# A change to a kernel

A Trainium2 kernel in raw Bass. Each change is traced through the code before it is run; then its result is given, and at the end why.

## The inputs

The reference program's inputs, by name, type and shape:

~~~text
x: float32 [8, 128, 128, 128]
L0_conv_f: float32 [12]
L1_conv_a1: float32 [1, 128, 64, 2]
L1_conv_b1: float32 [64, 128, 32, 2]
L1_conv_c1: float32 [32, 64, 32, 2]
L1_conv_d1: float32 [32, 64, 1, 2]
L1_conv_a2: float32 [1, 128, 64, 2]
L1_conv_b2: float32 [64, 128, 32, 2]
L1_conv_c2: float32 [32, 64, 32, 2]
L1_conv_d2: float32 [32, 64, 1, 2]
~~~

## The kernel

This version passes the check below. Parts that the changes do not touch are left out, as marked.

~~~python
from contextlib import ExitStack
import concourse.bass as bass
from concourse import mybir
F32 = mybir.dt.float32
F16 = mybir.dt.float16
AX = mybir.AxisListType
ALU = mybir.AluOpType
ACT = mybir.ActivationFunctionType
B, C, H, W = 8, 128, 128, 128
TAPS = 12
UPS = 2 * H + TAPS - 2
TAIL = UPS - 2 * 128
IMGS = 4
QUADS = C // IMGS
NQ = B * QUADS
# ... lines 16 to 19 left out
TR = IMGS * TAIL
# ... lines 21 to 24 left out
X_SCALE = 128.0
UNITS6 = 16
HALF = 4
SLOTS = 2 * HALF
UNIT_PAIR = (0, 1, 2) * 5 + (1,)
AUX = 3
YQ = 16
APP1_AT, OUT_AT, APP0_AT = (3, 3, 5, 5), (7, 7, 9, 9), (11, 11, 14, 14)
ON_PE = bass.OrderedEngineSet([mybir.EngineType.PE])
# ... lines 34 to 37 left out
def carry(eng, carried):
    eng.sem_inc(carried, 1)
def phase1(nc, x, ut_d, dt_d, dtail_d, mask_d, dfth_d, dftw_d, ones_d, x1, spec):
    with ExitStack() as ctx:
        def sb(name, shape, dt_=F32):
            return ctx.enter_context(nc.sbuf_tensor(name, shape, dt_))
        def sem(name):
            return ctx.enter_context(nc.semaphore(name))
        ring = ctx.enter_context(nc.psum_tensor("ring1", [128, 4, 2, 512], F32))
        ut = sb("ut", [128, UPS])
        dt = sb("dt", [128, LO + H - HI0])
        dtail = sb("dtail", [TR, IMGS * TLN + TLN])
        mask = sb("mask", [TR, IMGS, TAIL])
        dfth = sb("dfth", [128, 128])
        dftw = sb("dftw", [128, 2, 128])
        ones = sb("ones", [128, 128])
        xb = sb("xb", [128, SLOTS, IMGS, W])
        x1b = sb("x1b", [128, SLOTS, IMGS, W])
        g = sb("g", [128, 2, IMGS, W])
        uth = sb("uth", [128, 2, UPS], F16)
        dth = sb("dth", [128, 2, LO + H - HI0], F16)
        dtailh = sb("dtailh", [TR, 2, IMGS * TLN + TLN], F16)
        A = sb("A", [128, 2, 2, IMGS, UPS], F16)
        At = sb("At", [128, 2, 2, IMGS, TAIL], F16)
        Y = sb("Y", [128, 2, 2, IMGS, 2, UPS], F16)
        Yb = sb("Yb", [128, 2, 2, 2, IMGS, TAIL], F16)
        L = sb("L", [128, 2, 2, UPS])
        Lt = sb("Lt", [TR, UPS])
        Yf = sb("Yf", [128, IMGS, 2, UPS])
        Yt = sb("Yt", [TR, 2, 2, UPS], F16)
        Ytf = sb("Ytf", [TR, 2, UPS])
        Yc = sb("Yc", [TR, 2, 2, IMGS, TAIL], F16)
        Z = sb("Z", [128, 2, 2, 2, IMGS, H], F16)
        Zt = sb("Zt", [TR, 2, 2, H], F16)
        fm = sb("fm", [128, 6])
# ... lines 73 to 79 stand in the diff
        tot = sb("tot", [128, HALF, 2])
        sq = sb("sq", [128, HALF])
        var = sb("var", [128, HALF])
        std = sb("std", [128, HALF])
        rstd = sb("rstd", [128, 2, HALF])
        nmr = sb("nmr", [128, 2, HALF])
        st2 = sb("st2", [128, QUADS, 2, 3])
        sm2 = sb("sm2", [128, 2, QUADS, 2])
        mvx = sb("mvx", [128, 2, QUADS, IMGS])
        tt2 = sb("tt2", [128, 5])
        rs2 = sb("rs2", [128, 3])
        c_ld = sem("c_ld")
# ... lines 92 to 98 stand in the diff
        e_ah, e_al, e_at = sem("e_ah"), sem("e_al"), sem("e_at")
        e_l, e_lt = sem("e_l"), sem("e_lt")
        e_yf, e_yha, e_yhp, e_yl = sem("e_yf"), sem("e_yha"), sem("e_yhp"), sem("e_yl")
        e_ytf, e_yth, e_ytl, e_yb, e_yc = [sem(n) for n in ("e_ytf", "e_yth", "e_ytl", "e_yb", "e_yc")]
        e_zh, e_zl, e_zth, e_ztl = sem("e_zh"), sem("e_zl"), sem("e_zth"), sem("e_ztl")
        e_x1, e_g, e_p6, e_s6 = sem("e_x1"), sem("e_g"), sem("e_p6"), sem("e_s6")
        k_f, k_bn, k_sm, k_mv, k_tot, k_m2, k_var, k_sd, k_rs, k_nm = [sem(n) for n in (
            "k_f", "k_bn", "k_sm", "k_mv", "k_tot", "k_m2", "k_var", "k_sd", "k_rs", "k_nm")]
        b_bn, b_sm, b_x, b_tot, b_m2, b_dif, b_var, b_sd, b_rs, b_dc = [sem(n) for n in (
            "b_bn", "b_sm", "b_x", "b_tot", "b_m2", "b_dif", "b_var", "b_sd", "b_rs", "b_dc")]
        carried = [sem(f"carried_{n}") for n in ("pool", "dve")]
        x_v = x.rearrange("b c h w -> h (b c) w")
        ld_consts = ((ut, ut_d), (dt, dt_d), (dtail, dtail_d), (mask, mask_d), (dfth, dfth_d), (dftw, dftw_d),
                     (ones, ones_d))
        def pair_of(k, u):
            return (9 * k + u) % 4
        def steps(eng, first, body, last, drain, hinted=False):
            def loop(end):
                if hinted:
                    return nc.Fori(0, end, engines=ON_PE, hint_back_edge=True)
                return eng.Fori(0, end)
            first()
            with loop(B - 1) as b:
# ... lines 122 to 124 left out
            with loop(3) as i:
                body(4 * (B - 1) + i, lambda k: 8 * i + 3 + k, None)
# ... lines 127 to 130 left out
        def _(sp):
            def load(p, slot):
                sp.dma_start(xb[:, 2 * slot:2 * slot + 2].rearrange("p q i w -> p (q i) w"),
                             x_v[:, bass.ds(8 * p, 8), :]).then_inc(x_ld[slot], 16)
            def store(h, par):
                sp.wait_ge(e_x1, 4 * h + 4)
# ... lines 137 to 153 stand in the diff
                for dst, src in ld_consts:
                    sp.dma_start(dst[:], src).then_inc(c_ld, 16)
                load(2, 2)
                load(3, 3)
            def body(t, jq, s6):
                for i in range(4):
                    sp.wait_ge(e_x1, 8 * t + 2 + 2 * i)
# ... lines 161 to 163 left out
                if s6 is not None:
                    store_spectra(s6)
            def drain():
                store(63, 1)
# ... lines 168 to 174 stand in the diff
            def ground(q, k, half):
                if k % HALF == 0:
                    pool.wait_ge(k_nm, half + 1)
                wait(pool, p_s1, 2 * (q - 1))
                carry(pool, carried[0])
                pool.tensor_scalar(g[:, k % 2].rearrange("p i w -> p (i w)"),
                                   xb[:, k % SLOTS].rearrange("p i w -> p (i w)"),
                                   rstd[:, k // HALF % 2, k % HALF:k % HALF + 1],
                                   nmr[:, k // HALF % 2, k % HALF:k % HALF + 1],
                                   ALU.mult, ALU.add).then_inc(g_ok, 1)
            def step(q, k, half=None):
                e = k % 2
                def high(m):
                    pool.wait_ge(e_yf, 4 * q + m + 1)
                    carry(pool, carried[0])
                    pool.tensor_copy(Y[:, e, 0, m], Yf[:, m]).then_inc(e_yhp, 1)
                def low(m):
                    if m % 2:
                        pool.wait_ge(e_yha, 2 * q + m // 2 + 1)
                    else:
                        pool.wait_ge(e_yhp, 2 * q + m // 2 + 1)
                    pool.tensor_tensor(Y[:, e, 1, m], Yf[:, m], Y[:, e, 0, m], ALU.subtract).then_inc(e_yl, 1)
# ... lines 197 to 208 stand in the diff
                ground(0, 0, 0)
                ground(1, 1, 0)
                for q in range(4):
                    step(q, q, (q + 2) // HALF)
            def body(t, jq, s6):
                for k in range(8):
                    step(8 * t + 4 + k, k + 4, 2 * t + (6 + k) // HALF)
            def last():
                for k in range(4):
                    step(252 + k, k + 4, 63 if k < 2 else None)
            steps(pool, first, body, last, lambda: None)
        @block.tensor
        def _(pe):
            def pairs(out, data, const, start=False, stop=False):
                for n, (v, c) in enumerate(((0, 0), (0, 1), (1, 0))):
                    mm = pe.matmul(out, data(v), const(c), start=(start and n == 0), stop=(stop and n == 2),
                                   skip_group_check=True)
                return mm
            def up_rows(q, k, n, pr):
                for m in range(2):
                    mm = pe.matmul(ring[:, pr, m, 0:UPS], g[:, k % 2, 2 * n + m, :], ut[:], start=True, stop=True)
                mm.then_inc(p_s1, 1)
            def up_cols(k, m, pr):
                for t in range(2):
                    mm = pairs(ring[:, pr, t, 0:UPS], lambda v: A[:, k % 2, v, m, 128 * t:128 * t + 128],
                               lambda v: uth[:, v, :], start=True, stop=True)
                mm.then_inc(p_s2, 1)
            def down_rows(q, o, pr):
                for m in range(IMGS):
# ... lines 238 to 244 left out
                for wt in range(2):
                    bank = ring[:, pr, wt, :]
                    mm = pairs(bank.rearrange("p (i h) -> p i h", i=IMGS)[:, :, TL0:H],
                               lambda v: Yt[:, o, v, 128 * wt:128 * wt + 128],
                               lambda v: dtailh[:, v, 0:IMGS * TLN], stop=True)
                mm.then_inc(p_s3, 1)
            def tails(e, o, pr, up, down):
                if down:
# ... lines 253 to 256 left out
                    mm = pairs(zt[:, TL0:H], lambda v: Yc[:, o, v].rearrange("p i t -> p (i t)"),
                               lambda v: dtailh[:, v, IMGS * TLN:], stop=True)
                if up:
                    mm = pairs(ring[0:TR, pr, 1, 0:UPS], lambda v: At[:, e, v].rearrange("p i t -> p (i t)"),
                               lambda v: uth[:, v, :], start=True, stop=True)
                if up or down:
                    mm.then_inc(p_tl, 1)
            def down_cols(o, pr):
                bank = ring[:, pr, 0, :]
                for m in range(IMGS):
                    for t, (lo, hi) in enumerate(((0, LO), (HI0, W))):
                        pairs(bank[:, 128 * m + lo:128 * m + hi], lambda v: Z[:, o, v, t, m, :],
# ... lines 269 to 277 stand in the diff
                    if after is not None:
                        pe.wait_ge(e_s6, UNITS6 * after + 13)
                    up_cols(k, 0, pr[0])
                    wait(pe, e_yf, 4 * q)
                    if after is not None:
                        pe.wait_ge(e_s6, UNITS6 * after + 14)
                    up_cols(k, 1, pr[1])
                if up:
                    pe.wait_ge(e_al, 2 * q + 2)
                else:
                    pe.wait_ge(e_ytf, NQ)
                    pe.wait_ge(e_ztl, NQ - 1)
# ... lines 290 to 310 stand in the diff
                if up:
                    pe.wait_ge(e_at, q + 1)
                tails(e, o, pr[3], up, down)
                if nxt:
                    pe.wait_ge(g_ok, q + 2)
                    pe.wait_ge(e_yf, 4 * q + 1)
                    up_rows(q + 1, k + 1, 0, pr[4])
                if up:
                    pe.wait_ge(e_yf, 4 * q + 2)
                    up_cols(k, 2, pr[5])
                    if down:
                        pe.wait_ge(e_zl, q)
                    up_cols(k, 3, pr[6])
                if nxt:
# ... lines 325 to 358 stand in the diff
                                  start=True, stop=True)
                        mm = pe.matmul(ring[:, pr, 1, 128 * n:128 * n + 128], G[:, 64 + s, :],
                                       dftw[:, 0 if s == 0 else 1, :], start=True, stop=True)
                    mm.then_inc(p_s6, 1)
            def first():
                pe.wait_ge(c_ld, 16 * len(ld_consts))
                pe.wait_ge(c_up, 1)
                pe.wait_ge(k_mv, 1)
                pe.matmul(ring[:, 0, 1, 400:400 + 2 * HALF], ones[:], mv[:].rearrange("p q s -> p (q s)"),
                          start=True, stop=True).then_inc(p_st, 1)
                pe.wait_ge(g_ok, 1)
# ... lines 370 to 380 stand in the diff
            def last():
                for k in range(4):
                    step(252 + k, k + 4, nxt=k < 3)
            def drain():
                step(NQ, 0, up=False, nxt=False)
                step(NQ + 1, 1, up=False, nxt=False, down=False, batch=B - 1)
                pe.wait_ge(b_tot, B)
                spectra(B - 1, None)
            steps(pe, first, body, last, drain, hinted=True)
        @block.scalar
        def _(act):
            def root(h):
                act.wait_ge(k_var, h + 1)
                act.activation(std[:], var[:], ACT.Sqrt).then_inc(k_sd, 1)
# ... lines 395 to 401 stand in the diff
                    act.wait_ge(p_s2, 4 * q + m + 1)
                    wait(act, e_yf, 4 * q + m - 1)
                    act.activation(L[:, m % 2], ring[:, pr[u], :, 0:UPS], ACT.Copy, scale=SLOPE).then_inc(e_l, 1)
                def high(m):
                    act.wait_ge(e_yf, 4 * q + m + 1)
                    act.activation(Y[:, e, 0, m], Yf[:, m], ACT.Copy).then_inc(e_yha, 1)
                if up:
                    sloped(0, 0)
# ... lines 410 to 415 stand in the diff
                        act.activation(Yb[:, o, :, t], Y[:, o, :, :, t, 256:UPS], ACT.Copy).then_inc(e_yb, 1)
                    act.wait_ge(p_s3, q)
                    act.activation(Z[:, o, 0].rearrange("p t i h -> p t (i h)"), ring[:, pr[2]], ACT.Copy
                                   ).then_inc(e_zh, 1)
                if up:
                    high(1)
                if up:
                    act.wait_ge(p_tl, q + 1)
                    wait(act, e_ytf, q)
                    act.activation(Lt[:], ring[0:TR, pr[3], 1, 0:UPS], ACT.Copy, scale=SLOPE).then_inc(e_lt, 1)
                if down:
                    act.wait_ge(p_tl, q + 1)
                    act.activation(Zt[:, o, 0, :], ring[0:TR, pr[3], 0, 0:H], ACT.Copy).then_inc(e_zth, 1)
                if nxt:
                    a_high(q + 1, k + 1, 0, pr[4])
# ... lines 431 to 452 stand in the diff
                    act.wait_ge(p_s6, UNITS6 * b + j + 1)
                    if j >= 2:
                        act.wait_ge(e_s6, UNITS6 * b + j - 1)
                    act.activation(psb[:, j % 2, :], ring[:, pair_of(5, 9 + j), 0, :], ACT.Copy,
                                   scale=rs2[:, 0:1]).then_inc(e_p6, 1)
            def first():
                root(0)
# ... lines 460 to 470 stand in the diff
            def last():
                for k in range(4):
                    step(252 + k, k + 4, nxt=k < 3, j5=26 + k)
            def drain():
                step(NQ, 0, up=False, nxt=False, j5=30)
                step(NQ + 1, 1, up=False, nxt=False, down=False, j5=31, batch=B - 1)
                spectra(B - 1)
            steps(act, first, body, last, drain)
        @block.vector
        def _(dve):
            def x_stats(loads, par, part):
                dve.wait_ge(x_ld[2 * par + part], 16 * loads)
                carry(dve, carried[1])
                for n in (2 * part, 2 * part + 1):
                    dve.bn_stats(st[:, n].rearrange("p v s -> p (v s)"),
                                 xb[:, par * HALF + n].rearrange("p i w -> p (i w)")).then_inc(k_bn, 1)
            def x_sums(h):
                dve.wait_ge(k_bn, 4 * h + 4)
                wait(dve, p_st, h)
                carry(dve, carried[1])
                dve.tensor_tensor(mv[:, :, 0], st[:, :, 0, 1], st[:, :, 1, 1], ALU.add)
                dve.tensor_tensor(sm[:, 0], st[:, :, :, 1], st[:, :, :, 1], ALU.mult).then_inc(k_sm, 1)
                dve.wait_ge(k_sm, 2 * h + 1)
                dve.scalar_tensor_tensor(out=sm[:, 1], in0=st[:, :, :, 2], scalar=1.0 / 256, in1=sm[:, 0],
                                         op0=ALU.mult, op1=ALU.add).then_inc(k_sm, 1)
                dve.wait_ge(k_sm, 2 * h + 2)
                dve.tensor_tensor(mv[:, :, 1], sm[:, 1, :, 0], sm[:, 1, :, 1], ALU.add).then_inc(k_mv, 1)
            def stats_copy(h, pr):
                dve.wait_ge(p_st, h + 1)
                carry(dve, carried[1])
                dve.tensor_scalar(tot[:].rearrange("p q s -> p (q s)"), ring[:, pr, 1, 400:400 + 2 * HALF], 0.5, None,
                                  ALU.mult).then_inc(k_tot, 1)
            def stats_var(h):
                dve.wait_ge(k_tot, h + 1)
                dve.tensor_tensor(sq[:], tot[:, :, 0], tot[:, :, 0], ALU.mult).then_inc(k_m2, 1)
                dve.wait_ge(k_m2, 2 * h + 1)
                dve.tensor_tensor(var[:], tot[:, :, 1], sq[:], ALU.subtract).then_inc(k_m2, 1)
                dve.wait_ge(k_m2, 2 * h + 2)
                dve.tensor_scalar(var[:], var[:], 0.0, EPS, ALU.max, ALU.add).then_inc(k_var, 1)
            def stats_out(h, par):
                dve.wait_ge(k_sd, h + 1)
                if not isinstance(h, int) or h >= 2:
                    dve.wait_ge(g_ok, 4 * (h - 1))
                dve.reciprocal(rstd[:, par, :], std[:]).then_inc(k_rs, 1)
                dve.wait_ge(k_rs, h + 1)
                dve.scalar_tensor_tensor(out=nmr[:, par, :], in0=tot[:, :, 0], scalar=-1.0, in1=rstd[:, par, :],
                                         op0=ALU.mult, op1=ALU.mult).then_inc(k_nm, 1)
            def batch_in(b):
                dve.wait_ge(b_bn, QUADS * (b + 1))
                wait(dve, p_st2, b)
                carry(dve, carried[1])
                wide = [128, QUADS, IMGS]
                dve.tensor_tensor(mvx[:, 0], st2[:, :, 0, 1:2].to_broadcast(wide), st2[:, :, 1, 1:2].to_broadcast(wide),
                                  ALU.add)
                dve.tensor_tensor(sm2[:, 0], st2[:, :, :, 1], st2[:, :, :, 1], ALU.mult).then_inc(b_sm, 1)
                dve.wait_ge(b_sm, 2 * b + 1)
                dve.scalar_tensor_tensor(out=sm2[:, 1], in0=st2[:, :, :, 2], scalar=1.0 / 256, in1=sm2[:, 0],
                                         op0=ALU.mult, op1=ALU.add).then_inc(b_sm, 1)
                dve.wait_ge(b_sm, 2 * b + 2)
                dve.tensor_tensor(mvx[:, 1], sm2[:, 1, :, 0:1].to_broadcast(wide), sm2[:, 1, :, 1:2].to_broadcast(wide),
                                  ALU.add).then_inc(b_x, 1)
            def batch_out(b, pr):
                dve.wait_ge(p_st2, b + 1)
                carry(dve, carried[1])
                dve.tensor_scalar(tt2[:, 0:2], ring[:, pr, 1, 500:502], 0.5, None, ALU.mult).then_inc(b_tot, 1)
                dve.wait_ge(b_tot, b + 1)
                dve.tensor_tensor(tt2[:, 2:3], tt2[:, 0:1], tt2[:, 0:1], ALU.mult).then_inc(b_m2, 1)
                dve.wait_ge(b_m2, b + 1)
                dve.tensor_tensor(tt2[:, 3:4], tt2[:, 1:2], tt2[:, 2:3], ALU.subtract).then_inc(b_dif, 1)
                dve.wait_ge(b_dif, b + 1)
                dve.tensor_scalar(tt2[:, 3:4], tt2[:, 3:4], 0.0, EPS, ALU.max, ALU.add).then_inc(b_var, 1)
                dve.wait_ge(b_sd, b + 1)
                dve.reciprocal(rs2[:, 0:1], tt2[:, 4:5]).then_inc(b_rs, 1)
                dve.wait_ge(b_rs, b + 1)
                dve.tensor_scalar(rs2[:, 1:2], rs2[:, 0:1], -1.0, None, ALU.mult)
                dve.scalar_tensor_tensor(out=rs2[:, 2:3], in0=tt2[:, 0:1], scalar=-float(H * W),
                                         in1=rs2[:, 0:1], op0=ALU.mult, op1=ALU.mult).then_inc(b_dc, 1)
                dve.wait_ge(b_dc, b + 1)
            def a_low(q, k, n, pr):
                dve.wait_ge(e_ah, 2 * q + n + 1)
                dve.tensor_tensor(A[:, k % 2, 1, 2 * n:2 * n + 2, :], ring[:, pr, :, 0:UPS],
                                  A[:, k % 2, 0, 2 * n:2 * n + 2, :], ALU.subtract).then_inc(e_al, 1)
            def y_tail(o, q):
                dve.wait_ge(e_ytl, q)
                wide = [TR, 2, IMGS, TAIL]
                dve.tensor_tensor(Yc[:, o], Yt[:, o, :, 256:UPS].unsqueeze(2).to_broadcast(wide),
                                  mask[:].unsqueeze(1).to_broadcast(wide), ALU.mult).then_inc(e_yc, 1)
            def step(q, k, up=True, nxt=True, down=True, rows=True, j5=None, half=None, loads=1, stored=None,
# ... lines 559 to 564 stand in the diff
                    dve.tensor_tensor(Yf[:, m], ring[:, pr[u], :, 0:UPS], L[:, m % 2], ALU.max).then_inc(e_yf, 1)
                if up:
                    yf(0, 0)
# ... lines 568 to 580 stand in the diff
                                      Z[:, o, 0].rearrange("p t i h -> p t (i h)"), ALU.subtract).then_inc(e_zl, 1)
                    dve.wait_ge(e_zth, q)
                    dve.tensor_tensor(Zt[:, o, 1, :], ring[0:TR, pr[3], 0, 0:H], Zt[:, o, 0, :],
                                      ALU.subtract).then_inc(e_ztl, 1)
                if up:
                    dve.wait_ge(e_lt, q + 1)
# ... lines 587 to 612 stand in the diff
                    if stored is not None:
                        dve.wait_ge(x1_st[stored[0]], 16 * stored[1] + 16)
# ... lines 615 to 623 stand in the diff
                    n0 = 1 if j == 0 else 0
                    if j == 0:
# ... lines 626 to 634 stand in the diff
                dve.wait_ge(c_ld, 16 * len(ld_consts))
                dve.tensor_reduce(fm[:, 0:1], ut[:], AX.X, ALU.max)
                dve.tensor_reduce(fm[:, 1:2], ut[:], AX.X, ALU.min).then_inc(k_f, 1)
# ... lines 638 to 657 left out
                x_stats(1, 0, 0)
                x_stats(1, 0, 1)
                x_sums(0)
                stats_copy(0, 0)
                stats_var(0)
                stats_out(0, 0)
                a_low(0, 0, 0, pair_of(-1, 4))
                a_low(0, 0, 1, pair_of(-1, 7))
                for q in range(4):
                    step(q, q, down=q >= 1, rows=q >= 2, j5=q - 2, half=1)
            def body(t, jq, s6):
                for k in range(8):
                    j5 = jq(k) - 1 if s6 is None else (jq(k) - 1) % QUADS
                    step(8 * t + 4 + k, k + 4, j5=j5, half=2 * t + 2 + k // HALF, loads=t + 2,
                         stored=(1 - k // HALF, t + k // HALF) if k % HALF == 1 else None, batch=s6 if k == 5 else None)
                    if k == 5 and s6 is not None:
                        spectra(s6)
            def last():
                for k in range(4):
                    step(252 + k, k + 4, nxt=k < 3, j5=26 + k, stored=(1, 31) if k == 1 else None)
            def drain():
                step(NQ, 0, up=False, nxt=False, j5=30)
                step(NQ + 1, 1, up=False, nxt=False, down=False, j5=31, batch=B - 1)
                spectra(B - 1)
# ... lines 682 to 684 left out
        def sb(name, shape, dt=F32):
            return ctx.enter_context(nc.sbuf_tensor(name, shape, dt))
# ... lines 687 to 693 left out
def factors(nc, bst_d, cst_d, dst_d, am_d, alt_d, b_hi, b_lo, w_hi, w_lo, am):
    with ExitStack() as ctx:
        def sb(name, shape, dt=F32):
            return ctx.enter_context(nc.sbuf_tensor(name, shape, dt))
        def sem(name):
            return ctx.enter_context(nc.semaphore(name))
        ps = ctx.enter_context(nc.psum_tensor("ps_w", [128, 8, 512], F32))
# ... lines 701 to 731 left out
        def _(pe):
            pe.wait_ge(f_neg, 1)
            for u in range(16):
# ... lines 735 to 738 left out
                for n in range(8):
                    mm = pe.matmul(ps[:, u % 8, 64 * n:64 * n + 64], cst[r, 8 * (u % 8) + n, :], dst[r, :],
                                   start=True, stop=True)
                mm.then_inc(f_wp, 1)
        @block.gpsimd
        def _(pool):
            pool.wait_ge(f_ext, 1)
            pool.partition_all_reduce(top[:], ext[:], 128, bass.bass_isa.ReduceOp.absmax).then_inc(f_top, 1)
        @block.scalar
        def _(act):
            act.wait_ge(f_sc, 1)
            for z in range(2):
                act.activation(b_hi[:, z], stage[:, z], ACT.Copy, scale=inv[:, 0:1]).then_inc(f_hi, 1)
        @block.vector
        def _(dve):
# ... lines 754 to 783 left out
            dve.tensor_scalar(back[:], mag[:, 0:1], mag[:, 1:2], X_SCALE, ALU.mult, ALU.mult).then_inc(k[4], 1)
# ... lines 785 to 806 left out
def modes(nc, spec, b_hi, b_lo, w_hi, w_lo, am, fd):
    with ExitStack() as ctx:
        def sb(name, shape, dt=F32):
            return ctx.enter_context(nc.sbuf_tensor(name, shape, dt))
        def sem(name):
            return ctx.enter_context(nc.semaphore(name))
        ring = ctx.enter_context(nc.psum_tensor("ring2", [128, 4, 2, 512], F32))
# ... lines 814 to 816 left out
        xin = sb("xin", [128, 2, B, 2, MODES])
        xs = sb("xs", [128, 2, MODES, 2, 2, B], F16)
        pout = sb("pout", [128, 2, 2, B, MODES])
        ft = sb("ft", [128, 2, B, 2, MODES])
# ... lines 821 to 832 left out
        carried = sem("carried2")
# ... lines 834 to 842 left out
        def _(sp):
            def load(s, z):
                sp.dma_start(xin[:, z].rearrange("p b r y -> p (b r y)"),
                             spec[bass.ds(64 * z + s, 1)].rearrange("s c b m -> (s c) (b m)")).then_inc(x_ld[z], 16)
            def store(s):
                sp.wait_ge(e_aux, first_aux(s + 1) + 8)
                for z in range(2):
                    sp.dma_start(fd[:, bass.ds(64 * z + s, 1)].rearrange("b s o m -> (s o) b m"),
# ... lines 851 to 856 left out
            with sp.Fori(1, MODES - 1) as s:
# ... lines 858 to 866 left out
        def _(pool):
            def current(s, z):
                for part, w in ((0, w_hi), (1, w_lo)):
                    pool.tensor_copy(wcur[:, z, part, :], w[:, z, bass.ds(s, 1)].rearrange("p s v y -> p (s v y)")
                                     ).then_inc(w_cur[z], 1)
            def convert(s, z):
# ... lines 873 to 876 left out
                carry(pool, carried)
# ... lines 878 to 885 left out
            with pool.Fori(1, MODES) as s:
                pool.wait_ge(p_bld, 32 * s - 16)
                carry(pool, carried)
                current(s, 0)
                pool.wait_ge(p_bld, 32 * s)
                carry(pool, carried)
# ... lines 892 to 895 left out
        def _(pe):
            def build(s, n):
# ... lines 898 to 902 left out
                elif n >= 3:
                    pe.wait_ge(e_lo, 16 * s + n - 2)
                elif n == 0 and not isinstance(s, int):
                    pe.wait_ge(e_lo, 16 * s - 3)
                elif n == 1:
                    wait(pe, e_lo, 16 * s)
                for k in range(4):
                    for part, (b, w) in enumerate(((b_hi, 0), (b_hi, 1), (b_lo, 0))):
                        for t in range(2):
                            r = slice(64 * t, 64 * t + 64)
                            mm = pe.matmul(ring[:, UNIT_PAIR[n], t, 128 * k:128 * k + 128], b[r, z, 4 * u + k, :],
                                           wcur[r, z, w, :], start=(part == 0), stop=(part == 2))
                            if k == 3 and part == 2:
                                mm.then_inc(p_bld, 1)
            def apply(s, z, j, g, bank):
# ... lines 918 to 921 left out
                for n in range(YQ):
# ... lines 923 to 926 left out
                    mm = pe.matmul(o[:, 0:16], Ml[:, z, y, :], xs[:, z, y, 0].rearrange("p r b -> p (r b)"),
                                   start=False, stop=True)
                mm.then_inc(p_aux, 1)
            def out(j, g, bank):
                pe.wait_ge(e_aux, g - 1)
                u, h = divmod(j, 2)
                for z in range(2):
                    for r in range(2):
                        mm = pe.matmul(ring[:, AUX, bank, 256 * z:256 * z + 256], am[:, z, r, C * u:C * u + C],
                                       pout[:, z, r, 4 * h:4 * h + 4, :].rearrange("p b y -> p (b y)"),
                                       start=(r == 0), stop=(r == 1))
                mm.then_inc(p_aux, 1)
# ... lines 939 to 952 left out
            with nc.Fori(1, MODES, engines=ON_PE, hint_back_edge=True) as s:
# ... lines 954 to 966 left out
        def _(act):
# ... lines 968 to 985 left out
            with act.Fori(1, MODES) as s:
# ... lines 987 to 995 left out
        def _(dve):
# ... lines 997 to 1037 left out
            with dve.Fori(2, MODES) as s:
# ... lines 1039 to 1043 left out
def phase3(nc, fd, x1, iy_d, ix_d, out):
    with ExitStack() as ctx:
        def sb(name, shape):
            return ctx.enter_context(nc.sbuf_tensor(name, shape, F32))
        def sem(name):
            return ctx.enter_context(nc.semaphore(name))
        ring = ctx.enter_context(nc.psum_tensor("ring3", [128, 8, 512], F32))
        iy = sb("iy", [128, W])
        ix = sb("ix", [128, H])
        F = sb("F", [128, 2, C, 2 * MODES])
        zb = sb("zb", [128, 2, IMGS * H])
# ... lines 1055 to 1067 left out
        def _(sp):
# ... lines 1069 to 1074 left out
            def load_x(h, e):
                for n in range(2):
                    sp.dma_start(xq[:, e, 8 * n:8 * n + 8, :],
                                 x1[:, bass.ds(16 * h + 8 * n, 8), :]).then_inc(r_ld, 16)
            def store(h, e):
                sp.wait_ge(e_o, 4 * (h + 1))
                sp.dma_start(out_v[:, bass.ds(16 * h, 16), :], xq[:, e]).then_inc(o_st[e % 2], 16)
            for e in range(2):
                sp.sem_inc(o_st[e], 16)
# ... lines 1084 to 1107 left out
        def _(pe):
            pe.wait_ge(c_ld, 32)
            def quad(q, k, first):
                if k < 64:
# ... lines 1112 to 1114 left out
                    for m in range(IMGS):
                        mm = pe.matmul(ring[:, k % 4, 128 * m:128 * m + 128], F[:, k // 32, 4 * (k % 32) + m, :],
                                       ix[:], start=True, stop=True)
                    mm.then_inc(p_z, 1)
            def final(q, k):
                pe.wait_ge(e_z, q + 1)
                wait(pe, e_o, q - 3)
                for m in range(IMGS):
                    mm = pe.matmul(ring[:, 4 + k % 4, 128 * m:128 * m + 128], zb[:, k % 2, 128 * m:128 * m + 128], iy[:],
                                   start=True, stop=True)
                mm.then_inc(p_o, 1)
# ... lines 1126 to 1161 left out
def layouts(inputs):
# ... lines 1163 to 1173 left out
    for m in range(IMGS):
        rows = slice(TAIL * m, TAIL * m + TAIL)
# ... lines 1176 to 1181 left out
    dfth = np.concatenate([cos[:, 0:65], sin[:, 1:64]], axis=1)
# ... lines 1183 to 1189 left out
    rows = (np.arange(64), np.concatenate([[0], np.arange(63, 0, -1)]))
# ... lines 1191 to 1219 left out
~~~

## The check

Each version is built for the chip and then run in the instruction-level simulator with its race detector on. The run must end, and the outputs must be finite and agree with the reference within bounds. A version can fail by a data race, a semaphore race, a deadlock, NaN or inf, wrong values, a read of memory that it has not written, or a refusal by the build. The simulator fills memory that was never written with NaN and refuses most reads of bytes that still belong to an earlier tile.

## Change 1, to the kernel above

~~~diff
--- before.py
+++ after.py
@@ -73,7 +73,7 @@
         fac = sb("fac", [128, 2])
         G = sb("G", [128, 128, C])
         psb = sb("psb", [128, 2, 512])
-        sp_out = sb("sp_out", [128, 2, 2, 4, 128])
+        sp_out = sb("sp_out", [128, 4, 2, 4, 128])
         st = sb("st", [128, HALF, 2, 3])
         sm = sb("sm", [128, 2, HALF, 2])
         mv = sb("mv", [128, HALF, 2])
@@ -92,7 +92,7 @@
         c_up = sem("c_up")
         x_ld = [sem(f"x_ld{n}") for n in range(4)]
         x1_st = [sem("x1_st0"), sem("x1_st1")]
-        sp_st = [sem("sp_st0"), sem("sp_st1")]
+        sp_st = [sem(f"sp_st{n}") for n in range(4)]
         g_ok = sem("g_ok")
         p_s1, p_s2, p_s3, p_tl, p_s4, p_s5, p_s6 = [sem(n) for n in ("p_s1", "p_s2", "p_s3", "p_tl", "p_s4", "p_s5", "p_s6")]
         p_st, p_st2 = sem("p_st"), sem("p_st2")
@@ -137,17 +137,18 @@
                 sp.dma_start(x1[:, bass.ds(16 * h, 16), :],
                              x1b[:, 4 * par:4 * par + 4].rearrange("p q i w -> p (q i) w")).then_inc(x1_st[par], 16)
             def store_spectra(b):
-                with sp.Fori(0, UNITS6 // 2) as j2:
-                    for e in range(2):
-                        j = 2 * j2 + e
+                with sp.Fori(0, UNITS6 // 4) as j4:
+                    for e in range(4):
+                        j = 4 * j4 + e
                         sp.wait_ge(e_s6, UNITS6 * b + j + 1)
                         for z in range(2):
                             sp.dma_start(spec[bass.ds(64 * z + 4 * j, 4), :, bass.ds(b, 1), :]
                                          .rearrange("s c o m -> c s (o m)"),
                                          sp_out[:, e, z]).then_inc(sp_st[e], 16)
             def first():
+                for e in range(4):
+                    sp.sem_inc(sp_st[e], 32)
                 for e in range(2):
-                    sp.sem_inc(sp_st[e], 32)
                     sp.sem_inc(x1_st[e], 16)
                 load(0, 0)
                 load(1, 1)
@@ -168,7 +169,8 @@
                 store_spectra(B - 1)
                 for e in range(2):
                     sp.wait_ge(x1_st[e], 16 * 33)
-                    sp.wait_ge(sp_st[e], 32 + 2 * 16 * B * UNITS6 // 2)
+                for e in range(4):
+                    sp.wait_ge(sp_st[e], 32 + 2 * 16 * B * UNITS6 // 4)
             steps(sp, first, body, lambda: store(62, 0), drain)
         @block.gpsimd
         def _(pool):
@@ -197,12 +199,14 @@
                 high(0)
                 low(0)
                 low(1)
+                if half is not None and k % HALF == 3:
+                    ground(q + 1, k + 1, half)
                 pool.wait_ge(e_yth, q + 1)
                 pool.tensor_tensor(Yt[:, e, 1, :], Ytf[:, e, :], Yt[:, e, 0, :], ALU.subtract).then_inc(e_ytl, 1)
                 high(2)
                 low(2)
                 low(3)
-                if half is not None:
+                if half is not None and k % HALF != 2:
                     ground(q + 2, k + 2, half)
             def first():
                 pool.wait_ge(c_ld, 16 * len(ld_consts))
@@ -269,9 +273,16 @@
                               lambda v: dth[:, v, LO * t:LO * t + hi - lo], start=(m == 0 and t == 0))
                 pairs(bank.rearrange("p (i w) -> p i w", i=IMGS)[:, :, TL0:W], lambda v: Zt[:, o, v, :],
                       lambda v: dtailh[:, v, 0:IMGS * TLN], stop=True).then_inc(p_s4, 1)
-            def step(q, k, up=True, nxt=True, down=True, rows=True, next_half=None, batch=None, after=None):
+            def step(q, k, up=True, nxt=True, down=True, rows=True, next_half=None, last_half=None, batch=None,
+                     after=None):
                 e, o = k % 2, 1 - k % 2
                 pr = [pair_of(k, u) for u in range(9)]
+                def row_transform():
+                    pe.wait_ge(e_x1, q - 1)
+                    for m in range(IMGS):
+                        mm = pe.matmul(ring[:, pr[8], 1, 128 * m:128 * m + 128], x1b[:, (k - 2) % SLOTS, m, :],
+                                       dfth[:], start=True, stop=True)
+                    mm.then_inc(p_s5, 1)
                 if up:
                     pe.wait_ge(e_al, 2 * q + 1)
                     wait(pe, e_yf, 4 * q - 1)
@@ -290,21 +301,13 @@
                 if down:
                     if after is not None:
                         pe.wait_ge(e_s6, UNITS6 * after + 15)
+                    if last_half is not None:
+                        pe.wait_ge(k_tot, last_half + 1)
                     down_rows(q, o, pr[2])
                 wait(pe, e_x1, q - 1)
                 wait(pe, e_g, q - 2)
                 if after is not None:
                     pe.wait_ge(e_s6, UNITS6 * after + 16)
-                if next_half is not None:
-                    pe.wait_ge(k_mv, next_half + 1)
-                    pe.matmul(ring[:, pr[3], 1, 400:400 + 2 * HALF], ones[:], mv[:].rearrange("p q s -> p (q s)"),
-                              start=True, stop=True).then_inc(p_st, 1)
-                if batch is not None:
-                    pe.wait_ge(b_x, batch + 1)
-                    for s in range(2):
-                        mm = pe.matmul(ring[:, pr[3], 1, 500 + s:501 + s], mvx[:, s].rearrange("p q i -> p (q i)"),
-                                       ones[:, 0:1], start=True, stop=True)
-                    mm.then_inc(p_st2, 1)
                 if down:
                     pe.wait_ge(e_yb, 2 * q)
                     pe.wait_ge(e_yc, q)
@@ -325,34 +328,43 @@
                     pe.wait_ge(e_ytf, q + 1)
                     if down:
                         pe.wait_ge(e_ztl, q)
-                    if next_half is not None:
-                        pe.wait_ge(k_tot, next_half + 1)
-                    if batch is not None:
-                        pe.wait_ge(b_tot, batch + 1)
                     up_rows(q + 1, k + 1, 1, pr[7])
+                if next_half is not None:
+                    pe.wait_ge(k_mv, next_half + 1)
+                    pe.matmul(ring[:, pr[7], 1, 400:400 + 2 * HALF], ones[:], mv[:].rearrange("p q s -> p (q s)"),
+                              start=True, stop=True).then_inc(p_st, 1)
+                if nxt:
                     pe.wait_ge(e_al, 2 * q + 3)
+                if batch is not None:
+                    row_transform()
+                    pe.wait_ge(b_x, batch + 1)
+                    for s in range(2):
+                        mm = pe.matmul(ring[:, pr[7], 1, 500 + s:501 + s], mvx[:, s].rearrange("p q i -> p (q i)"),
+                                       ones[:, 0:1], start=True, stop=True)
+                    mm.then_inc(p_st2, 1)
                 if down:
                     pe.wait_ge(e_zl, q)
                     pe.wait_ge(e_ztl, q)
                     if not up:
                         pe.wait_ge(e_yf, 4 * NQ)
                     down_cols(o, pr[8])
-                if rows:
-                    pe.wait_ge(e_x1, q - 1)
-                    for m in range(IMGS):
-                        mm = pe.matmul(ring[:, pr[8], 1, 128 * m:128 * m + 128], x1b[:, (k - 2) % SLOTS, m, :],
-                                       dfth[:], start=True, stop=True)
-                    mm.then_inc(p_s5, 1)
+                if rows and batch is None:
+                    row_transform()
             def spectra(b, q):
-                if q is not None:
-                    pe.wait_ge(e_yf, 4 * q + 4)
-                    pe.wait_ge(e_al, 2 * q + 4)
-                    pe.wait_ge(e_x1, q)
                 pe.wait_ge(e_g, QUADS * (b + 1))
                 for j in range(UNITS6):
                     pr = pair_of(5, 9 + j)
                     if j >= 4:
                         pe.wait_ge(e_s6, UNITS6 * b + j - 3)
+                    elif j == 2:
+                        pe.wait_ge(b_tot, b + 1)
+                    if q is not None:
+                        if j < 2:
+                            pe.wait_ge(e_yf, 4 * q + 3 + j)
+                        elif j == 2:
+                            pe.wait_ge(e_al, 2 * q + 4)
+                        elif j == 3:
+                            pe.wait_ge(e_x1, q)
                     for n in range(4):
                         s = 4 * j + n
                         pe.matmul(ring[:, pr, 0, 128 * n:128 * n + 128], G[:, s, :], dftw[:, 0, :],
@@ -370,11 +382,13 @@
                 up_rows(0, 0, 0, pair_of(-1, 4))
                 up_rows(0, 0, 1, pair_of(-1, 7))
                 for q in range(4):
-                    step(q, q, down=q >= 1, rows=q >= 2, next_half=1 if q == 2 else None)
+                    step(q, q, down=q >= 1, rows=q >= 2, next_half=1 if q == 2 else None,
+                         last_half=1 if q == 3 else None)
             def body(t, jq, s6):
                 for k in range(8):
                     q = 8 * t + 4 + k
                     step(q, k + 4, next_half=2 * t + 2 + k // HALF if k % HALF == 2 else None,
+                         last_half=2 * t + 2 + k // HALF if k % HALF == 3 else None,
                          batch=s6 if k == 5 else None, after=s6 if k == 6 else None)
                     if k == 5 and s6 is not None:
                         spectra(s6, q)
@@ -395,7 +409,7 @@
             def a_high(q, k, n, pr):
                 act.wait_ge(p_s1, 2 * q + n + 1)
                 act.activation(A[:, k % 2, 0, 2 * n:2 * n + 2, :], ring[:, pr, :, 0:UPS], ACT.Copy).then_inc(e_ah, 1)
-            def step(q, k, up=True, nxt=True, down=True, rows=True, j5=None, next_half=None, batch=None):
+            def step(q, k, up=True, nxt=True, down=True, rows=True, j5=None, last_half=None, batch=None):
                 e, o = k % 2, 1 - k % 2
                 pr = [pair_of(k, u) for u in range(9)]
                 def sloped(m, u):
@@ -410,6 +424,8 @@
                     act.wait_ge(e_al, 2 * q + 2)
                     act.activation(At[:, e], A[:, e, :, :, 256:UPS], ACT.Copy).then_inc(e_at, 1)
                     sloped(1, 1)
+                if last_half is not None:
+                    root(last_half)
                 if down:
                     act.wait_ge(e_yl, 4 * q)
                     for t in range(2):
@@ -431,22 +447,20 @@
                 if up:
                     act.wait_ge(e_ytf, q + 1)
                     act.activation(Yt[:, e, 0, :], Ytf[:, e, :], ACT.Copy).then_inc(e_yth, 1)
-                if batch is not None:
-                    act.wait_ge(b_var, batch + 1)
-                    act.activation(tt2[:, 4:5], tt2[:, 3:4], ACT.Sqrt, scale=X_SCALE ** 2).then_inc(b_sd, 1)
                 if up:
                     sloped(2, 5)
                     sloped(3, 6)
                     high(3)
                 if nxt:
                     a_high(q + 1, k + 1, 1, pr[7])
-                if next_half is not None:
-                    root(next_half)
                 if rows:
                     act.wait_ge(p_s5, q - 1)
                     act.activation(G[:, :, bass.ds(4 * j5, IMGS)],
                                    ring[:, pr[8], 1, :].rearrange("p (i s) -> p s i", i=IMGS),
                                    ACT.Copy).then_inc(e_g, 1)
+                if batch is not None:
+                    act.wait_ge(b_var, batch + 1)
+                    act.activation(tt2[:, 4:5], tt2[:, 3:4], ACT.Sqrt, scale=X_SCALE ** 2).then_inc(b_sd, 1)
             def spectra(b):
                 act.wait_ge(b_dc, b + 1)
                 for j in range(UNITS6):
@@ -460,11 +474,11 @@
                 a_high(0, 0, 0, pair_of(-1, 4))
                 a_high(0, 0, 1, pair_of(-1, 7))
                 for q in range(4):
-                    step(q, q, down=q >= 1, rows=q >= 2, j5=q - 2, next_half=1 if q == 2 else None)
+                    step(q, q, down=q >= 1, rows=q >= 2, j5=q - 2, last_half=1 if q == 3 else None)
             def body(t, jq, s6):
                 for k in range(8):
                     j5 = jq(k) - 1 if s6 is None else (jq(k) - 1) % QUADS
-                    step(8 * t + 4 + k, k + 4, j5=j5, next_half=2 * t + 2 + k // HALF if k % HALF == 2 else None,
+                    step(8 * t + 4 + k, k + 4, j5=j5, last_half=2 * t + 2 + k // HALF if k % HALF == 3 else None,
                          batch=s6 if k == 5 else None)
                     if k == 5 and s6 is not None:
                         spectra(s6)
@@ -559,6 +573,11 @@
                      batch=None):
                 e, o = k % 2, 1 - k % 2
                 pr = [pair_of(k, u) for u in range(9)]
+                def x1_stats():
+                    dve.wait_ge(e_x1, q - 1)
+                    carry(dve, carried[1])
+                    dve.bn_stats(st2[:, bass.ds(j5, 1)].rearrange("p o v s -> p (o v s)"),
+                                 x1b[:, (k - 2) % SLOTS].rearrange("p i w -> p (i w)")).then_inc(b_bn, 1)
                 def yf(m, u):
                     dve.wait_ge(e_l, 4 * q + m + 1)
                     wait(dve, e_yl, 4 * (q - 1) + m + 1)
@@ -568,13 +587,13 @@
                     yf(1, 1)
                 if down:
                     y_tail(o, q)
-                if rows:
-                    dve.wait_ge(e_x1, q - 1)
-                    carry(dve, carried[1])
-                    dve.bn_stats(st2[:, bass.ds(j5, 1)].rearrange("p o v s -> p (o v s)"),
-                                 x1b[:, (k - 2) % SLOTS].rearrange("p i w -> p (i w)")).then_inc(b_bn, 1)
-                if batch is not None:
-                    batch_in(batch)
+                sums = half is not None and k % HALF == 2
+                if sums:
+                    x_sums(half)
+                elif rows:
+                    x1_stats()
+                if half is not None and k % HALF == 3:
+                    stats_out(half, (k // HALF + 1) % 2)
                 if down:
                     dve.wait_ge(e_zh, q)
                     dve.tensor_tensor(Z[:, o, 1].rearrange("p t i h -> p t (i h)"), ring[:, pr[2]],
@@ -587,26 +606,21 @@
                     wait(dve, e_ytl, q - 1)
                     dve.tensor_tensor(Ytf[:, e, :], ring[0:TR, pr[3], 1, 0:UPS], Lt[:], ALU.max).then_inc(e_ytf, 1)
                 if nxt:
-                    if half is not None and k % HALF == 2:
-                        stats_copy(half, pr[3])
                     a_low(q + 1, k + 1, 0, pr[4])
-                if batch is not None:
-                    batch_out(batch, pr[3])
                 if up:
                     yf(2, 5)
                     yf(3, 6)
-                if half is not None:
-                    if k % HALF < 2:
-                        x_stats(loads, (k // HALF + 1) % 2, k % HALF)
-                    if k % HALF == 2:
-                        stats_var(half)
+                if batch is not None:
+                    batch_in(batch)
+                if half is not None and k % HALF < 2:
+                    x_stats(loads, (k // HALF + 1) % 2, k % HALF)
+                if sums and rows:
+                    x1_stats()
                 if nxt:
                     a_low(q + 1, k + 1, 1, pr[7])
-                if half is not None:
-                    if k % HALF == 1:
-                        x_sums(half)
-                    if k % HALF == 2:
-                        stats_out(half, (k // HALF + 1) % 2)
+                if sums:
+                    stats_copy(half, pr[7])
+                    stats_var(half)
                 if down:
                     slot = (k - 1) % SLOTS
                     dve.wait_ge(p_s4, q)
@@ -615,9 +629,11 @@
                     dve.scalar_tensor_tensor(out=x1b[:, slot].rearrange("p i w -> p (i w)"), in0=ring[:, pr[8], 0, :],
                                              scalar=fac[:, 1:2], in1=xb[:, slot].rearrange("p i w -> p (i w)"),
                                              op0=ALU.mult, op1=ALU.add).then_inc(e_x1, 1)
+                if batch is not None:
+                    batch_out(batch, pr[7])
             def spectra(b):
                 for j in range(UNITS6):
-                    dve.wait_ge(sp_st[j % 2], 32 * (8 * b + j // 2 + 1))
+                    dve.wait_ge(sp_st[j % 4], 32 * (4 * b + j // 4 + 1))
                     dve.wait_ge(e_p6, UNITS6 * b + j + 1)
                     q_ps = ring[:, pair_of(5, 9 + j), 1, :].rearrange("p (n m) -> p n m", n=4)
                     p_sb = psb[:, j % 2, :].rearrange("p (n m) -> p n m", n=4)
@@ -626,9 +642,9 @@
                         dve.tensor_scalar(sp_out[:, 0, 1, 0, :], q_ps[:, 0, :], rs2[:, 0:1], None, ALU.mult)
                         dve.tensor_copy(sp_out[:, 0, 0, 0, 1:], p_sb[:, 0, 1:])
                         dve.tensor_tensor(sp_out[:, 0, 0, 0, 0:1], p_sb[:, 0, 0:1], rs2[:, 2:3], ALU.add)
-                    dve.scalar_tensor_tensor(out=sp_out[:, j % 2, 0, n0:, :], in0=q_ps[:, n0:, :],
+                    dve.scalar_tensor_tensor(out=sp_out[:, j % 4, 0, n0:, :], in0=q_ps[:, n0:, :],
                                              scalar=rs2[:, 0:1], in1=p_sb[:, n0:, :], op0=ALU.mult, op1=ALU.add)
-                    dve.scalar_tensor_tensor(out=sp_out[:, j % 2, 1, n0:, :], in0=q_ps[:, n0:, :],
+                    dve.scalar_tensor_tensor(out=sp_out[:, j % 4, 1, n0:, :], in0=q_ps[:, n0:, :],
                                              scalar=rs2[:, 1:2], in1=p_sb[:, n0:, :], op0=ALU.mult,
                                              op1=ALU.add).then_inc(e_s6, 1)
             def first():
~~~

### Trace

1. Hunks in order.
 - `sp_out` grows from 2 to 4 slots; `sp_st` from 2 to 4 semaphores.
 - SP: `store_spectra` loops 4 trips of 4; the initial `sem_inc(sp_st[e], 32)` and the final waits cover 4 slots.
 - Pool: the `ground` for k%4==3 moves earlier, to before the e_yth wait, and targets q+1; k%4==2 no longer grounds.
 - PE: `row_transform` is a helper; the statistics matmul moves from bank (pr[3],1) to (pr[7],1), after up_rows n=1; the batch matmul moves to (pr[7],1) after e_al and row_transform; the k_tot wait goes to the next step before down_rows; b_tot goes to spectra j==2; spectra waits are split by j.
 - ACT: root moves to the next step (`last_half`); the batch Sqrt moves after the G write.
 - DVE: x1_stats, x_sums, stats_out, stats_copy, batch_in and batch_out are reordered.

2. Space. `sp_out` is 2·2·4·128·4 = 8192 bytes per partition before and 16384 after. Printed phase1 tensors, in bytes, with UPS=266, TAIL=10, TR=40: ut 1064, mask 160, dfth 512, dftw 1024, ones 512, xb 8·512·4=16384, x1b 16384, g 4096, uth 1064, A 2·2·4·266·2=8512, At 320, Y 2·2·4·2·266·2=17024, Yb 640, L 4256, Lt 1064, Yf 8512, Yt 2128, Ytf 2128, Yc 320, Z 2·2·2·4·128·2=8192, Zt 1024, G 65536, psb 4096, sp_out 16384, mvx 2·32·4·4=1024, st2 768, sm2 512, and some hundreds more. dt, dth, dtail and dtailh depend on LO, HI0 and TLN from lines left out; at most a few KiB in all. The sum is near 184,000 before those, at most about 190 KB with them. The usable figure of the Trainium skill's SBUF page is about 208 KiB = 212,992. The gap is well over 5 KiB unless outer tensors stay allocated; those stand in lines left out.

3. Spectra slots. DVE waits `sp_st[j % 4]` ≥ 32·(4b + j//4 + 1). For b=0, j=0: 32, met by the initial increment. For j=4: 64, met by the two DMAs of j=0. For b=1, j=0: 32·5=160 = 32 + 4·32, all of batch 0. The final value is 32 + 2·16·8·16//4 = 32+1024 = 1056 = 32 + 32 units·32. Two DMAs share one semaphore, but the wait asks for the full total, and the next pair on that slot cannot start before e_s6 of the later unit. The j==0 branch writes slot 0 and j%4=0. Closed by the count.

4. Does SP now issue early or late relative to others? `store_spectra` waits on e_s6 in the same order, 16 per batch. Semaphore count rises by 2 per phase; the limit is below the 256 on the core, of which some are reserved. Printed names give about 85. Closed.

5. Pool grounds. Old: step q grounds q+2. New: k%4 in {0,1}: ground q+2 with k+2 → k%4 2 and 3, same half. k%4==2: none. k%4==3: early ground(q+1), kind 0, then late ground(q+2), kind 1. So 4 mod 4 = 0 is grounded one step later. The half in step(q=3): first() passes (3+2)//4=1; ground(4,4,1): `k % HALF == 0` waits k_nm ≥ 2. ground(5,5,1) follows. In body k=3: half 2t+(9)//4=2t+2; ground(8t+8, k=8), correct half: image-quad 8t+8 is half 2t+2. In body k=7: half 2t+13//4=2t+3; quad 8t+12 is half 2t+3. In last(), half=63 if k<2: ground(254), ground(255). k=3 of the last has half None. Good: the t of the last body trip is 30, k=7: half 63, quad 252 and 253. Total is 256.
 g slot: ground(q+1) has `wait(pool, p_s1, 2*(q))`, as called with q+1: 2·q means row transforms of quads ≤ q−1 done; slot (k+1)%2 was last held by quad q−1. Closed by that wait.

6. Deadlock around the half. Take step q=2 (k=2, h=1). DVE: yf0, yf1, y_tail, x_sums(1) (k_bn ≥ 8: x_stats at k=0 and k=1 in steps 0,1, each 2: 4+4=8; good), p_st ≥ 1 from first. k_mv=2. Then zl, ytl, ytf, a_low(3,0), yf2, yf3, x1_stats (rows = True), a_low(3,1,pr7), stats_copy (p_st≥2), stats_var. PE step 2: up_rows(3, n=1, pr7), then the statistics matmul after k_mv≥2, into (pr[7],1) columns 400..407. up_rows writes 0:266. start=True there clears the written bits of the bank; up_rows groups are already complete, so nothing accumulates. But PE write to a bank while ACT a_high / DVE a_low read it: the question is a bank conflict.

7. Bank question. After up_rows n=1 the p_s1 increment lets ACT run `a_high(q+1,k+1,1,pr[7])`, reading `ring[:, pr[7], :, 0:UPS]`, both banks, while PE issues the statistics matmul to (pr[7],1). The matmul waits only k_mv ≥ next_half+1, which DVE meets early, before yf(2). Nothing printed orders ACT's read of bank (pr7,1) with this PE write. Before the change, the matmul stood at (pr[3],1) before tails, whose completion p_tl gated the ACT readers; there the reads came after all PE writes. In the new code `pe.wait_ge(e_al, 2*q+3)` comes after the statistics matmul, not before. e_al 2q+3 is a_low(q+1,0), not the pr[7] reading in any case; the pr[7] reading is e_al 2q+4.

8. Can ACT actually overlap? ACT order: sloped(2), sloped(3), high(3), then a_high(n=1). ACT waits p_s1 ≥ 2(q+1)+2. PE: up_cols(k,3) then waits `e_ytf ≥ q+1`, e_ztl, then up_rows n=1, then k_mv, already met. PE issues the matmul directly behind. TensorE completes in order; p_s1 fires at the last up_rows matmul, and the statistics matmul (N=8, fp32) completes shortly after. ACT's sloped(3) waits p_s2 from up_cols(k,3), which precedes; if ACT is already past high(3), it reads at p_s1. Since sloped(3) and high(3) need yf(3) from DVE (high waits e_yf 4q+4), ACT is usually later than PE by microseconds. A timing-based simulator would then see no overlap, but a race detector by ordering sees an unordered pair: PE write at (pr7,1) cols 400:408 against ACT read of cols 0:266. Bytes are disjoint; the conflict is the bank one. Is the pair ordered through another chain? ACT read waits p_s1 only, whose increment comes from the earlier matmul. The write is after that in PE order. high(3) waits e_yf 4q+4, from DVE; DVE's yf(3) follows x_sums, which does not wait this p_st. No chain orders it.

9. The batch matmul: (pr[7],1) cols 500:502 comes after e_al ≥ 2q+3 and row_transform and b_x ≥ batch+1. DVE: batch_in comes after yf(3) and before a_low(q+1,1,pr7). So a_low's and a_high's reads of (pr7,1) run beside the PE write also: b_x fires, DVE then goes to x_stats (k=5: k%4=1, yes) and a_low, reading pr[7] both banks in 0:266 while PE writes col 500. Again unordered. ACT's a_high is unordered with it too. x_stats runs between b_x and a_low, which makes the overlap unlikely on time but not ordered.

10. Does the passing version contain a comparable unordered pair? Old: statistics matmul at (pr[3],1) cols 400, before tails, then DVE stats_copy reads (pr3,1) after p_st≥h+1, possibly with tails writing (pr3,1) `ring[0:TR, pr, 1, 0:UPS]`; but stats_copy came after Ytf's p_tl chain, so ordered; and batch_out was likewise after. ACT and DVE reads then were after p_tl. PE's next write to pr[3] waited k_tot and b_tot. So the old code ordered bank accesses against PE writes strictly. However ACT's Lt read of (pr3,1) and Zt of (pr3,0) against DVE's reads were ordered too: ytf waits e_lt, and stats_copy follows. The old down_cols/row_transform pair uses (pr8,0) and (pr8,1), separate banks; e_x1 and e_g guard reuse.

11. Readers of one bank in the new code: stats_copy (DVE) follows a_low, which follows a_high by e_ah. Ordered. batch_out reads after x1b's write. Ordered with ACT a_high by the same chain.

12. Remaining places. pair reuse: pr[7]=(9k+7)%4; the next writer of that pair is u=11, i.e. next step u=2, down_rows, guarded by the new `k_tot ≥ last_half+1`. first q=3: last_half=1 and k_tot ≥2: yes. Batch: spectra j=2 uses pair_of(5,11)=(45+11)%4=0, and pr[7] for k=5 is 52%4=0; b_tot waits there. Right. In drain, `spectra(B-1,None)` follows the explicit b_tot wait.
 Drain: step(NQ+1) with nxt=False, batch: row_transform is run under `batch is not None`, replacing rows; good. Batch matmul with pair pr[7], k=1: 16%4=0; a_high there is absent, so no conflict.
 Deadlock: in the k=5 step DVE batch_in needs b_bn ≥ 32(b+1), and x1_stats of this step precedes it. batch_out is after e_x1 and p_s4; down_cols waits e_zl only. ACT Sqrt after G needs b_var, from DVE batch_out, which waits p_st2. No cycle. k=3: stats_out needs k_sd from root after sloped(1,1); root needs k_var from the step before. g_ok wait 4(h−1): h=2 needs 4 grounds, done. PE down_rows waits k_tot, given by the previous DVE step. No cycle; pool's early ground needs k_nm, from stats_out before Z, whose zh needs p_s3; no return edge.

13. Weighing. The statistics and batch matmuls write bank (pr7,1) behind an increment that already releases ScalarE and then VectorE to read that bank; no printed wait orders them. The PSUM page of the Trainium skill says same-bank accesses by two engines collide even at disjoint columns. A detector that looks at byte ranges only would let it through, since the columns are disjoint; then nothing else found fails. The first meeting would be step q=2 of `first()`. The forecast is a data race over a PSUM bank, with fair doubt over how the detector counts banks.

Verdict before the run: it fails with a data race (chance of passing: 36 in 100).

### Result

The version failed with a data race.

~~~text
PsumBankConflict: PSUM bank conflict (core 0): Activation READ(ring1) and the earlier PE WRITE(ring1) both use PSUM bank 3, partitions 0-31, and nothing orders them: the earlier instruction is PE instruction #252 and engine Activation is only synchronized with PE instructions through #251.
Prior Instruction I-1886 :  PE Matmult wait:S[k_mv]>=2 out=[dt.float32@ring1_set+1936:[[4096, 128], [1, 8]]] in=[dt.float32@mv_set:[[8, 128], [1, 8]], dt.float32@ones_set:[[128, 128], [1, 128]]] start_tensor_calc=True stop_tensor_calc=True tile_size=(128, 128) tile_position=(0, 0)  update:S[p_st]++1
Current Instruction I-7437 : ACT Activation wait:S[p_s1]>=8 out=[dt.float16@A_set+2660:[[4256, 128], [1, 532]]] in=[dt.float32@ring1_set+1024:[[4096, 128], [512, 2], [1, 266]], 0, 1, 0] func=ActivationFunctionType.Copy  update:S[e_ah]++1
~~~

## Trying a fix

Steps 7 and 9 found it. ScalarE's `p_s1` ≥ 8 is step q=2, n=1, on pair 1; PE #252, waiting `k_mv` ≥ 2, follows the last counted matmul #251. Both `pr[7]` matmuls need the two readers finished: `e_al` ≥ 2q+4, since `a_low` follows `a_high` through `e_ah`.

~~~diff
--- before.py
+++ after.py
@@ -332,4 +332,5 @@
                 if next_half is not None:
                     pe.wait_ge(k_mv, next_half + 1)
+                    pe.wait_ge(e_al, 2 * q + 4)
                     pe.matmul(ring[:, pr[7], 1, 400:400 + 2 * HALF], ones[:], mv[:].rearrange("p q s -> p (q s)"),
                               start=True, stop=True).then_inc(p_st, 1)
@@ -339,4 +340,6 @@
                     row_transform()
                     pe.wait_ge(b_x, batch + 1)
+                    if nxt:
+                        pe.wait_ge(e_al, 2 * q + 4)
                     for s in range(2):
                         mm = pe.matmul(ring[:, pr[7], 1, 500 + s:501 + s], mvx[:, s].rearrange("p q i -> p (q i)"),
~~~

Each matmul now follows both reads of its bank. The second `a_low` needs only `up_rows`, `up_cols` and earlier results, and VectorE reaches it before it waits for `p_st` or `p_st2`, so no cycle appears. The drain has no such reader, and `if nxt` keeps an unreachable count out of it. `k_tot` and `b_tot` still guard the next writers. A second fault hidden in the moved steps or in left-out lines remains the main risk. Chance of passing: 85 in 100.

The patched version passed the check.

The run confirms that the version with both waits passes. The reported conflict is the statistics matmul's, which the first wait closes; the batch wait was not tested alone, and the patched version was not run on a chip. One sentence above needs a correction: before the second `a_low` VectorE does wait for `p_st` in `x_sums` and for `p_st2` in `batch_in`, but only for counts that earlier matmuls give, so there is still no cycle. This is a cure: each matmul follows the last read of the `up_rows` results in the bank it shares. It gives up the overlap of these matmuls, and of `down_cols` behind them, with the `pr[7]` readers. In the statistics steps the 2q+3 wait now adds nothing. In the batch steps inside the loop it is still needed: it stands before `row_transform`, which writes pair `pr[8]`, the same pair as `pr[4]`, from which `a_low` with n=0 reads. The check reported no other place.

## Why change 1 failed

The PSUM page of the Trainium skill gives the rule: two engines must not use one bank in one quadrant at once, even at different columns, so something must order them. Before the change the matmuls stood ahead of `tails`, whose `p_tl` released that bank's readers.

On silicon, overlapping accesses raise `PSUM_COLLISION` and can return wrong data. The window is one short matmul or two; how often they would overlap was not measured.

The trace in hindsight. Step 7 decided it, and step 13 placed it correctly at q=2 of `first()`.

Six side claims are false.

- Step 1: "the ground for k%4==3 moves earlier". A step with k%4==3 keeps its late `ground(q + 2, k + 2, half)` and gains an early one, in place of the ground that k%4==2 used to do.
- Step 4: "Printed names give about 85". After the change `phase1` has 66 semaphores.
- Step 4: "Semaphore count rises by 2 per phase". It rises by 2 in `phase1` alone; the change touches no other phase.
- Step 6 lists `ytl` among DVE's work. Pool increments `e_ytl`; DVE's increment there is `e_ztl`.
- Step 8: "sloped(3) and high(3) need yf(3)". Only `high(3)` does: `sloped(3, 6)` waits for `e_yf` ≥ 4q+2, and `yf(3, 6)` itself waits for the `e_l` of that `sloped`.
- Step 12: "down_cols waits e_zl only". The code also waits at `pe.wait_ge(e_ztl, q)`, and for `e_yf` when `not up`.

None of them touches the finding.

The result settles the doubt in steps 8 and 13: between two engines in PSUM the checker judges one bank in one quadrant and ordering, not byte ranges or likely timing. Step 9's second fault, the batch matmuls against `a_low` and `a_high`, is real by the code, though no run reported it. The patched version closes it with its own wait. Step 2's total rested partly on left-out lines.

To carry over. When a small matmul is moved into a PSUM bank that another matmul group fills, check that it is issued before the increment that releases that bank's readers, or waits until those readers are done; disjoint columns do not help, though different quadrants would.
